# A change to a kernel

A Trainium2 kernel in Tile for eight cores. Each change is traced through the code before it is run; then its result is given, and at the end why.

## The inputs

From the reference program:

~~~python
kernel_name = 'mk_adaln_d1_jaxref_r8_ad3f20'
_drawn_inputs = setup_float32
def setup_float32(seed: int=0):
    np.random.seed(seed)
    _w = jnp.asarray
    def _L0_attn_setup():
        import jax, jax.numpy as jnp
        import numpy as np
        NUM_HEADS = 16
        LN_EPS = 1e-05
        key = jax.random.key(0)
        ks = jax.random.split(key, 5)
        B, S, E = (4, 128, 128)
        x = jax.random.normal(ks[0], (B, S, E), dtype=jnp.float32)
        Wq = jax.random.normal(ks[1], (E, E), dtype=jnp.float32) * E ** (-0.5)
        Wk = jax.random.normal(ks[2], (E, E), dtype=jnp.float32) * E ** (-0.5)
        Wv = jax.random.normal(ks[3], (E, E), dtype=jnp.float32) * E ** (-0.5)
        Wo = jax.random.normal(ks[4], (E, E), dtype=jnp.float32) * E ** (-0.5)
        gamma = jnp.ones((E,), dtype=jnp.float32)
        beta = jnp.zeros((E,), dtype=jnp.float32)
        return {'x': x, 'Wq': Wq, 'Wk': Wk, 'Wv': Wv, 'Wo': Wo, 'gamma': gamma, 'beta': beta}
    _L0_attn_in = _L0_attn_setup()
    def _L0_ffn_setup():
        import jax, jax.numpy as jnp
        import numpy as np
        E, K = (8, 2)
        key = jax.random.key(0)
        ks = jax.random.split(key, 5)
        B, S, H, I = (2, 128, 128, 512)
        scale_h = 1.0 / np.sqrt(H)
        scale_i = 1.0 / np.sqrt(I)
        return {'hidden_states': jax.random.normal(ks[0], (B, S, H), jnp.float32), 'conf_w': jax.random.normal(ks[1], (E, H), jnp.float32) * 0.1 * scale_h, 'conf_b': jnp.zeros((E,), jnp.float32), 'gate_w': jax.random.normal(ks[2], (E, I, H), jnp.float32) * scale_h, 'up_w': jax.random.normal(ks[3], (E, I, H), jnp.float32) * scale_h, 'down_w': jax.random.normal(ks[4], (E, H, I), jnp.float32) * scale_i, 'wealth': jnp.ones((E,), jnp.float32)}
    _L0_ffn_in = _L0_ffn_setup()
    _L0_c = _w((lambda *s: np.random.randn(*s).astype(np.float32) * 0.05)(8, 128))
    _L0_wmod = _w((lambda *s: np.random.randn(*s).astype(np.float32) * 0.05)(128, 6 * 128) * 128 ** (-0.5))
    _d = {'L0_attn_x': _L0_attn_in['x'], 'L0_attn_Wq': _L0_attn_in['Wq'], 'L0_attn_Wk': _L0_attn_in['Wk'], 'L0_attn_Wv': _L0_attn_in['Wv'], 'L0_attn_Wo': _L0_attn_in['Wo'], 'L0_attn_gamma': _L0_attn_in['gamma'], 'L0_attn_beta': _L0_attn_in['beta'], 'L0_ffn_conf_w': _L0_ffn_in['conf_w'], 'L0_ffn_conf_b': _L0_ffn_in['conf_b'], 'L0_ffn_gate_w': _L0_ffn_in['gate_w'], 'L0_ffn_up_w': _L0_ffn_in['up_w'], 'L0_ffn_down_w': _L0_ffn_in['down_w'], 'L0_ffn_wealth': _L0_ffn_in['wealth'], 'L0_c': _L0_c, 'L0_wmod': _L0_wmod}
    _x0 = _d['L0_attn_x']
    _d['L0_attn_x'] = jax.random.normal(jax.random.fold_in(jax.random.key(0), 1), (8, 512, 128), dtype=_x0.dtype)
    del _x0
    return _d
def setup_float32(seed=0):
    import zlib
    import numpy as np
    out = dict(_drawn_inputs(seed))
    spreads = {'L0_attn_gamma': (1.0, 0.2),
     'L0_attn_beta': (0.0, 0.33),
     'L0_ffn_conf_b': (0.0, 0.1),
     'L0_ffn_wealth': (1.0, 0.2)}
    factors = {}
    for name, (base, spread) in spreads.items():
        noise = np.random.default_rng([zlib.crc32(name.encode()), seed]).standard_normal(out[name].shape)
        drawn = base * np.exp(spread * noise) if base else spread * noise
        out[name] = jnp.asarray(drawn.astype(out[name].dtype))
    for name, factor in factors.items():
        out[name] = (out[name] * factor).astype(out[name].dtype)
    return out
def setup_inputs():
    return {k: jnp.asarray(v).astype(jnp.bfloat16) for k, v in setup_float32(0).items()}
~~~

## The kernel

This version passes the check below.

~~~python
import concourse.bass as bass
import concourse.tile as tile
from concourse import mybir
F32 = mybir.dt.float32
BF = mybir.dt.bfloat16
AF = mybir.ActivationFunctionType
OP = mybir.AluOpType
AX = mybir.AxisListType
CORES = ("core_a", "core_b", "hbm")
GROUP = [list(range(8))]
EPS = 1e-5
SCALE = 8 ** -0.5
LOW = -3.0e38
def input_shard_spec():
    return {
        "L0_attn_x": (CORES, None, None),
        "L0_c": (CORES, None),
        "L0_ffn_gate_w": (CORES, None, None),
        "L0_ffn_up_w": (CORES, None, None),
        "L0_ffn_down_w": (CORES, None, None),
    }
def kernel(tc, ins, outs):
    nc = tc.nc
    V, S, T, G = nc.vector, nc.scalar, nc.tensor, nc.gpsimd
    out = outs[0]
    x_d = ins["L0_attn_x"]
    with tc.sbuf_pool(name="cst", bufs=1) as cst, tc.sbuf_pool(name="wk", bufs=3) as wk, \
            tc.psum_pool(name="sc", bufs=2) as scp, tc.psum_pool(name="one", bufs=1) as onep:
        def t(shape, dt, name):
            return cst.tile(shape, dt, name=name)
        def load(shape, name, src, eng=nc.sync):
            tl = t(shape, BF, name)
            eng.dma_start(out=tl[:], in_=src)
            return tl
        x_b = t([128, 4, 128], BF, "x_b")
        xv = x_d[0].rearrange("(t p) e -> p t e", p=128)
        wmod = t([128, 768], BF, "wmod")
        nc.sync.dma_start(out=x_b[:, 0], in_=xv[:, 0])
        c_col = load([128, 1], "c_col", ins["L0_c"][:, :].rearrange("o p -> p o"), nc.scalar)
        S.preload_act_table_set("exp_and_others")
        nc.sync.dma_start(out=wmod[:, 0:256], in_=ins["L0_wmod"][:, 0:256])
        nc.sync.dma_start(out=x_b[:, 1:4], in_=xv[:, 1:4])
        raw = {n: load([128, 128], "raw" + n, ins["L0_attn_" + n][:, :]) for n in ("Wk", "Wq", "Wv")}
        nc.sync.dma_start(out=wmod[:, 256:768], in_=ins["L0_wmod"][:, 256:768])
        raw["Wo"] = load([128, 128], "rawWo", ins["L0_attn_Wo"][:, :])
        gam = load([128, 1], "gam", ins["L0_attn_gamma"][:].unsqueeze(1))
        bet = load([128, 1], "bet", ins["L0_attn_beta"][:].unsqueeze(1))
        cw = load([8, 128], "cw", ins["L0_ffn_conf_w"][:, :])
        gw = load([128, 4, 128], "gw", ins["L0_ffn_gate_w"][0].rearrange("(p c) h -> p c h", c=4))
        uw = load([128, 4, 128], "uw", ins["L0_ffn_up_w"][0].rearrange("(p c) h -> p c h", c=4))
        dw = load([128, 128, 4], "dw", ins["L0_ffn_down_w"][0].rearrange("h (p c) -> h p c", c=4))
        cb_row = load([1, 8], "cb_row", ins["L0_ffn_conf_b"][:].unsqueeze(0))
        wl = load([128, 8], "wl", ins["L0_ffn_wealth"][:].unsqueeze(0).broadcast_to([128, 8]))
        hT = t([128, 512], BF, "hT")
        WT = {n: t([128, 128], BF, n + "T") for n in ("Wq", "Wk", "Wv", "Wo", "Wg", "Wc")}
        QT = t([128, 512], BF, "QT")
        KT = t([128, 4, 512], BF, "KT")
        mine = t([128, 1536], BF, "mine")
        every = t([128, 8, 1536], BF, "every")
        bw = t([128, 128], F32, "bw")
        xb = t([128, 4, 128], F32, "xb")
        x1 = t([128, 4, 128], F32, "x1")
        h2T = t([128, 512], BF, "h2T")
        hcT = t([128, 8, 512], BF, "hcT")
        cmb = t([128, 4, 8], BF, "cmb")
        cwT = t([128, 8], BF, "cwT")
        wlh = t([128, 8], F32, "wlh")
        gbb = t([128, 128], F32, "gbb")
        mod = t([128, 6], F32, "mod")
        ca1 = t([128, 1], F32, "ca1")
        cb1 = t([128, 1], F32, "cb1")
        ga = t([128, 1], F32, "ga")
        sb = t([128, 1], F32, "sb")
        sil = t([128, 1], BF, "sil")
        sg = t([128, 1], F32, "sg")
        ident = t([128, 128], BF, "ident")
        mhalf = t([128, 4], F32, "mhalf")
        m16 = t([128, 16], F32, "m16")
        hm = t([128, 4], F32, "hm")
        Vp = t([128, 4, 16, 9], BF, "Vp")
        ones1 = t([1, 128], BF, "ones1")
        top = t([128, 8], F32, "top")
        cent = t([128, 128], BF, "cent")
        rs1 = t([128, 4], F32, "rs1")
        mv1 = t([128, 4, 2], F32, "mv1")
        st1 = t([128, 4, 6], F32, "st1")
        obank = onep.tile([128, 2, 256], F32, name="O")
        def rstd(rs, var, n):
            G.tensor_scalar(out=rs, in0=var, scalar1=EPS, scalar2=None, op0=OP.add)
            G.tensor_tensor(out=rs, in0=rs, in1=mhalf[:, 0:n], op=OP.pow)
        z1 = t([128, 4, 128], BF, "z1")
        def norm1(eng, b):
            eng.tensor_scalar(out=z1[:, b], in0=x_b[:, b], scalar1=mv1[:, b, 0:1], scalar2=rs1[:, b:b + 1],
                              op0=OP.subtract, op1=OP.mult)
        def select(tile_, op, fill, base, pattern, cm):
            G.affine_select(out=tile_, in_=tile_, compare_op=op, fill=fill, base=base, pattern=pattern, channel_multiplier=cm)
        def clampgate(dst, src, n, nm):
            m = t([128, n], F32, "cg" + nm)
            s = t([128, n], F32, "cs" + nm)
            V.tensor_scalar(out=m[:], in0=src, scalar1=-1.0, scalar2=0.5, op0=OP.mult, op1=OP.max)
            V.tensor_scalar(out=s[:], in0=src, scalar1=0.0, scalar2=0.5, op0=OP.is_ge, op1=OP.subtract)
            V.tensor_tensor(out=m[:], in0=src, in1=m[:], op=OP.max)
            V.tensor_tensor(out=dst, in0=m[:], in1=s[:], op=OP.mult)
        def tok(b):
            return slice(b * 128, (b + 1) * 128)
        def qkv(b, tr, banks):
            sl = tok(b)
            zps = onep.tile([128, 128], BF, name=tr)
            T.transpose(out=zps[:], in_=z1[:, b], identity=ident[:])
            V.tensor_scalar(out=hT[:, sl], in0=zps[:], scalar1=ca1[:], scalar2=mod[:, 0:1], op0=OP.mult, op1=OP.add)
            yield
            if len(banks) == 3:
                kp, qp, vp = (onep.tile([128, 128], F32, name=n)[:] for n in banks)
            else:
                ps = onep.tile([128, 3, 128], F32, name=banks[0])
                kp, qp, vp = (ps[:, i] for i in range(3))
            T.matmul(out=kp, lhsT=WT["Wk"][:], rhs=hT[:, sl], start=True, stop=True)
            T.matmul(out=qp, lhsT=WT["Wq"][:], rhs=hT[:, sl], start=True, stop=True)
            T.matmul(out=vp, lhsT=hT[:, sl], rhs=WT["Wv"][:], start=True, stop=True)
            V.tensor_tensor(out=KT[:, :, sl], in0=kp.unsqueeze(1).broadcast_to([128, 4, 128]),
                            in1=hm[:].unsqueeze(2).broadcast_to([128, 4, 128]), op=OP.mult)
            (S.copy if b == 0 else V.tensor_copy)(out=QT[:, sl], in_=qp)
            yield
            V.tensor_copy(out=Vp[:, b, :, 0:8], in_=vp.rearrange("p (d h) -> p h d", h=16))
        def soft(qb):
            O = obank[:, qb % 2, 0:144].rearrange("p (h d) -> p h d", d=9)
            rec = wk.tile([128, 16], F32, name="rec")
            V.reciprocal(out=rec[:], in_=O[:, :, 8])
            a = wk.tile([128, 16, 8], BF, name="a", bufs=4)
            V.tensor_tensor(out=a[:], in0=O[:, :, 0:8], in1=rec[:].unsqueeze(2).broadcast_to([128, 16, 8]), op=OP.mult)
            return a
        def chain(qb, a):
            sl = tok(qb)
            ms = "m1" if qb == 1 else "m0"
            af = a[:].rearrange("p h d -> p (h d)")
            zp2 = onep.tile([128, 128], BF, name=ms)
            T.transpose(out=zp2[:], in_=af, identity=ident[:])
            st2 = wk.tile([128, 6], F32, name="st2")
            V.bn_stats(out=st2[:], in_=af)
            mv2 = wk.tile([128, 2], F32, name="mv2")
            V.bn_aggr(out=mv2[:], in_=st2[:])
            rs2 = wk.tile([128, 1], F32, name="rs2")
            rstd(rs2[:], mv2[:, 1:2], 1)
            lnT = wk.tile([128, 128], BF, name="lnT")
            V.tensor_copy(out=lnT[:], in_=zp2[:])
            yield
            ops = onep.tile([128, 128], F32, name=ms)
            T.matmul(out=ops[:], lhsT=lnT[:], rhs=WT["Wc"][:], start=True, stop=True)
            V.scalar_tensor_tensor(out=x1[:, qb], in0=ops[:], scalar=rs2[:], in1=xb[:, qb], op0=OP.mult, op1=OP.add)
            st3 = wk.tile([128, 6], F32, name="st3")
            V.bn_stats(out=st3[:], in_=x1[:, qb])
            mv3 = wk.tile([128, 2], F32, name="mv3")
            V.bn_aggr(out=mv3[:], in_=st3[:])
            rs3 = wk.tile([128, 1], F32, name="rs3")
            rstd(rs3[:], mv3[:, 1:2], 1)
            yield
            z3 = wk.tile([128, 128], BF, name="z3")
            V.tensor_scalar(out=z3[:], in0=x1[:, qb], scalar1=mv3[:, 0:1], scalar2=rs3[:], op0=OP.subtract, op1=OP.mult)
            yield
            zp3 = onep.tile([128, 128], BF, name=ms)
            T.transpose(out=zp3[:], in_=z3[:], identity=ident[:])
            V.tensor_scalar(out=h2T[:, sl], in0=zp3[:], scalar1=cb1[:], scalar2=sb[:], op0=OP.mult, op1=OP.add)
            yield
            lps = onep.tile([128, 8], F32, name=ms)
            T.matmul(out=lps[:], lhsT=h2T[:, sl], rhs=cwT[:], start=True, stop=False)
            T.matmul(out=lps[:], lhsT=ones1[:], rhs=cb_row[:], start=False, stop=True)
            yield
            th = wk.tile([128, 8], F32, name="th")
            S.activation(out=th[:], in_=lps[:], func=AF.Tanh, scale=0.5)
            bid = wk.tile([128, 8], F32, name="bid")
            V.scalar_tensor_tensor(out=bid[:], in0=th[:], scalar=1.0, in1=wlh[:], op0=OP.add, op1=OP.mult)
            m8 = wk.tile([128, 8], F32, name="m8")
            V.max(out=m8[:], in_=bid[:])
            mid = wk.tile([128, 1], F32, name="mid")
            V.tensor_scalar(out=mid[:], in0=m8[:, 0:1], scalar1=m8[:, 1:2], scalar2=-0.5, op0=OP.add, op1=OP.mult)
            V.tensor_copy(out=top[:, 0:2], in_=m8[:, 0:2])
            rep = wk.tile([128, 8], F32, name="rep")
            V.match_replace(out=rep[:], in_to_replace=top[:], in_values=bid[:], imm_value=LOW)
            yield
            tw = wk.tile([128, 8], F32, name="tw")
            S.activation(out=tw[:], in_=bid[:], func=AF.Tanh, bias=mid[:])
            V.tensor_scalar(out=rep[:], in0=rep[:], scalar1=LOW / 2, scalar2=0.5, op0=OP.is_le, op1=OP.mult)
            V.scalar_tensor_tensor(out=cmb[:, qb], in0=tw[:], scalar=1.0, in1=rep[:], op0=OP.add, op1=OP.mult)
            yield
            for q in range(2):
                bps = onep.tile([128, 4, 128], F32, name=ms)
                for e in range(4):
                    T.matmul(out=bps[:, e], lhsT=cmb[:, qb, 4 * q + e:4 * q + e + 1].broadcast_to([128, 128]), rhs=ident[:],
                             start=True, stop=True)
                V.tensor_tensor(out=hcT[:, 4 * q:4 * q + 4, sl], in0=bps[:], in1=h2T[:, sl].unsqueeze(1).broadcast_to([128, 4, 128]),
                                op=OP.mult)
                yield
        def expert_weights():
            for i, src in enumerate((lambda c: gw[:, c, :], lambda c: uw[:, c, :], lambda c: dw[:, :, c])):
                ps = onep.tile([128, 512], BF, name="w")
                for c in range(4):
                    T.transpose(out=ps[:, c * 128:(c + 1) * 128], in_=src(c), identity=ident[:])
                V.tensor_copy(out=mine[:, i * 512:(i + 1) * 512], in_=ps[:])
                yield
            with tc.collective(replica_groups=GROUP, shared_outs=[every[:]], sems=1) as cc:
                (recv,) = cc.sems
                cc.remote_dma_broadcast_einops(every[:], mine[:], remote_sem=recv, repeat="R p f -> S p R f")
                cc.wait_inc(recv, 16, acquire=[every[:]])
        def out_weights():
            mps = onep.tile([128, 4], F32, name="m1")
            for k in range(4):
                T.matmul(out=mps[:, k:k + 1], lhsT=wmod[:, (k + 2) * 128:(k + 3) * 128], rhs=sil[:], start=True, stop=True)
            V.tensor_copy(out=mod[:, 2:6], in_=mps[:])
            V.tensor_scalar(out=cb1[:], in0=mod[:, 4:5], scalar1=0.5, scalar2=1.0, op0=OP.mult, op1=OP.add)
            V.tensor_scalar(out=sb[:], in0=mod[:, 3:4], scalar1=0.5, scalar2=None, op0=OP.mult)
            clampgate(ga[:], mod[:, 2:3], 1, "a")
            V.tensor_scalar(out=raw["Wo"][:], in0=raw["Wo"][:], scalar1=ga[:], scalar2=None, op0=OP.mult)
            yield
            ps = onep.tile([128, 2, 128], BF, name="m1")
            T.transpose(out=ps[:, 0], in_=raw["Wo"][:], identity=ident[:])
            T.transpose(out=ps[:, 1, 0:8], in_=cw[:], identity=ident[0:8, 0:8])
            V.tensor_copy(out=WT["Wo"][:], in_=ps[:, 0])
            V.tensor_copy(out=cwT[:], in_=ps[:, 1, 0:8])
            V.tensor_scalar(out=WT["Wg"][:], in0=WT["Wo"][:], scalar1=gam[:], scalar2=None, op0=OP.mult)
            yield
            ps = onep.tile([128, 3, 128], F32, name="m1")
            T.matmul(out=ps[:, 0], lhsT=cent[:], rhs=WT["Wg"][:], start=True, stop=True)
            T.matmul(out=ps[:, 1], lhsT=bet[:].broadcast_to([128, 128]), rhs=WT["Wo"][:], start=True, stop=True)
            T.matmul(out=ps[:, 2], lhsT=sil[:].broadcast_to([128, 128]), rhs=wmod[:, 640:768], start=True, stop=True)
            V.tensor_copy(out=WT["Wc"][:], in_=ps[:, 0])
            V.tensor_copy(out=bw[:], in_=ps[:, 1])
            G.tensor_tensor(out=xb[:], in0=x_b[:], in1=bw[:].unsqueeze(1).broadcast_to([128, 4, 128]), op=OP.add)
            V.tensor_copy(out=gbb[:], in_=ps[:, 2])
            V.tensor_scalar(out=wlh[:], in0=wl[:], scalar1=0.5, scalar2=None, op0=OP.mult)
        queue = []
        def tick():
            for gen in queue[:]:
                if next(gen, "end") == "end":
                    queue.remove(gen)
        def finish(gen):
            for _ in gen:
                pass
        units = [(qb, kb, hh) for qb in range(4) for kb in [qb] + list(range(qb)) for hh in range(2)]
        scores, probs, souts = {}, {}, {}
        def score(k):
            if k >= len(units):
                return
            qb, kb, hh = units[k]
            sp = scores[k] = scp.tile([128, 2, 4, 128], F32, name="sc")
            for r in range(4):
                for jj in range(2):
                    j = 2 * hh + jj
                    T.matmul(out=sp[:, jj, r], lhsT=KT[32 * j:32 * j + 32, r, tok(kb)], rhs=QT[32 * j:32 * j + 32, tok(qb)],
                             start=True, stop=True)
        def expo(k):
            qb, kb, hh = units[k]
            P = probs[k] = wk.tile([128, 8, 128], BF, name="P", bufs=5)
            S.activation(out=P[:], in_=scores[k][:].rearrange("p a b q -> p (a b) q"), func=AF.Exp)
            if kb == qb:
                select(P[:], OP.is_ge, 0.0, 0, [[0, 8], [1, 128]], -1)
        def pv(k, half):
            if k < 0 or k >= len(units):
                return
            qb, kb, hh = units[k]
            O = obank[:, qb % 2, 0:144].rearrange("p (h d) -> p h d", d=9)
            first = kb == qb and hh == 0
            last = (k + 1 == len(units) or units[k + 1][0] != qb)
            for i in range(4 * half, 4 * half + 4):
                h = 8 * hh + i
                T.matmul(out=O[:, h], lhsT=probs[k][:, i], rhs=Vp[:, kb, h], start=(first and i == 0), stop=last,
                         skip_group_check=True)
            if last and half == 1:
                souts[qb] = soft(qb)
                queue.append(chain(qb, souts[qb]))
        hids, ffns, ys = {}, {}, {}
        def gateup(k):
            if k >= 32:
                return
            g, e = divmod(k, 8)
            if k % 3 == 0:
                gt, ut = (onep.tile([128, 4, 128], F32, name=n)[:] for n in ("w", "m1"))
            else:
                gu = scp.tile([128, 2, 4, 128], F32, name="sc")
                gt, ut = gu[:, 0], gu[:, 1]
            ffns[k] = (gt, ut)
            for c in range(4):
                T.matmul(out=gt[:, c], lhsT=every[:, e, c * 128:(c + 1) * 128], rhs=h2T[:, tok(g)], start=True, stop=True)
            for c in range(4):
                T.matmul(out=ut[:, c], lhsT=every[:, e, 512 + c * 128:512 + (c + 1) * 128], rhs=hcT[:, e, tok(g)],
                         start=True, stop=True)
        def hidden(k):
            if k >= 32:
                return
            gt, ut = ffns[k]
            sg_ = wk.tile([128, 4, 128], BF, name="sg_")
            S.activation(out=sg_[:], in_=gt, func=AF.Silu)
            hid = hids[k] = wk.tile([128, 4, 128], BF, name="hid")
            V.tensor_tensor(out=hid[:], in0=ut, in1=sg_[:], op=OP.mult)
        def down(k):
            if k < 0:
                return
            g, e = divmod(k, 8)
            if e == 0:
                ys[g] = obank[:, 0, 0:128] if g % 2 == 0 else onep.tile([128, 128], F32, name="m0")[:]
            y = ys[g]
            for c in range(4):
                T.matmul(out=y, lhsT=hids[k][:, c], rhs=every[:, e, 1024 + c * 128:1024 + (c + 1) * 128],
                         start=(e == 0 and c == 0), stop=(e == 7 and c == 3), skip_group_check=True)
            if e == 7:
                yg = wk.tile([128, 128], F32, name="yg")
                V.tensor_tensor(out=yg[:], in0=y, in1=gbb[:], op=OP.mult)
                res = wk.tile([128, 128], BF, name="res")
                V.tensor_tensor(out=res[:], in0=yg[:], in1=x1[:, g], op=OP.add)
                allr = t([128, 8, 128], BF, "allr%d" % g)
                with tc.collective(replica_groups=GROUP, shared_outs=[allr[:]], sems=1) as cc:
                    (recv2,) = cc.sems
                    cc.remote_dma_broadcast_einops(allr[:], res[:], remote_sem=recv2, repeat="R p f -> S p R f")
                    cc.wait_inc(recv2, 16, acquire=[allr[:]])
                nc.sync.dma_start(out=out[:, tok(g), :].rearrange("r p e -> p r e"), in_=allr[:])
        E = mybir.EngineType
        with tc.manual_schedule(engines={E.PE, E.Activation, E.DVE, E.Pool}):
            zer = t([128, 512], BF, "zer")
            V.memset(zer[:], 0.0)
            warm = onep.tile([128, 512], F32, name="m0")
            for _ in range(7):
                T.matmul(out=warm[:], lhsT=zer[:, 0:128], rhs=zer[:], start=True, stop=True)
            V.memset(ident[:], 0.0)
            V.memset(m16[:], SCALE)
            V.memset(mhalf[:], -0.5)
            select(ident[:], OP.not_equal, 1.0, 0, [[-1, 128]], 1)
            select(m16[:], OP.is_ge, 0.0, 0, [[-8, 16]], 1)
            select(m16[:], OP.is_ge, 0.0, 7, [[8, 16]], -1)
            G.memset(ones1[:], 1.0)
            G.memset(top[:], LOW)
            G.memset(cent[:], -1.0 / 128)
            select(cent[:], OP.not_equal, 127.0 / 128, 0, [[-1, 128]], 1)
            V.memset(Vp[:], 1.0)
            V.tensor_reduce(out=hm[:], in_=m16[:].rearrange("p (j r) -> p r j", r=4), axis=AX.X, op=OP.add)
            S.activation(out=sg[:], in_=c_col[:], func=AF.Tanh, scale=0.5)
            def bn(b):
                V.bn_stats(out=st1[:, b], in_=x_b[:, b])
            def aggr(b):
                V.bn_aggr(out=mv1[:, b], in_=st1[:, b])
            bn(0)
            aggr(0)
            rstd(rs1[:, 0:1], mv1[:, 0:1, 1], 1)
            V.scalar_tensor_tensor(out=sil[:], in0=sg[:], scalar=1.0, in1=c_col[:], op0=OP.add, op1=OP.mult)
            mps = onep.tile([128, 2], F32, name="m0")
            for k in range(2):
                T.matmul(out=mps[:, k:k + 1], lhsT=wmod[:, k * 128:(k + 1) * 128], rhs=sil[:], start=True, stop=True)
            V.tensor_scalar(out=ca1[:], in0=mps[:, 1:2], scalar1=0.5, scalar2=1.0, op0=OP.mult, op1=OP.add)
            V.tensor_scalar(out=mod[:, 0:1], in0=mps[:, 0:1], scalar1=0.5, scalar2=None, op0=OP.mult)
            bn(1)
            norm1(V, 0)
            aggr(1)
            rstd(rs1[:, 1:2], mv1[:, 1:2, 1], 1)
            wpa = scp.tile([128, 2, 1024], BF, name="sc")
            wpb = scp.tile([128, 2, 1024], BF, name="sc")
            first = qkv(0, "w", ("m0", "m1", "w"))
            for i, n in enumerate(("Wk", "Wq")):
                T.transpose(out=wpa[:, i, 0:128], in_=raw[n][:], identity=ident[:])
                S.copy(out=WT[n][:], in_=wpa[:, i, 0:128])
            next(first)
            T.transpose(out=wpb[:, 0, 0:128], in_=raw["Wv"][:], identity=ident[:])
            S.copy(out=WT["Wv"][:], in_=wpb[:, 0, 0:128])
            bn(2)
            bn(3)
            next(first)
            score(0)
            norm1(V, 1)
            finish(first)
            aggr(2)
            aggr(3)
            rstd(rs1[:, 2:4], mv1[:, 2:4, 1], 2)
            second = qkv(1, "m0", ("m1",))
            next(second)
            score(1)
            expo(0)
            finish(second)
            norm1(V, 2)
            norm1(V, 3)
            score(2)
            expo(1)
            queue += [out_weights(), qkv(2, "w", ("w",))]
            tick()
            for k in range(2, len(units)):
                n = len(units) - 1
                if k + 1 < len(units):
                    score(k + 1)
                else:
                    gateup(0)
                expo(k)
                pv(k - 2, 0)
                pv(k - 2, 1)
                tick()
                if k == 3:
                    queue.append(qkv(3, "w", ("w",)))
                if k == 5:
                    queue.append(expert_weights())
            pv(n - 1, 0)
            pv(n - 1, 1)
            hidden(0)
            gateup(1)
            pv(n, 0)
            pv(n, 1)
            hidden(1)
            tick()
            clampgate(gbb[:], gbb[:], 128, "b")
            gateup(2)
            for k in range(0, 32):
                hidden(k + 2)
                down(k)
                gateup(k + 3)
                tick()
~~~

## The check

Each version is built for the chip and then run in the instruction-level simulator with its race detector on. The run must end, and the outputs must be finite and agree with the reference within bounds. A version can fail by a data race, a semaphore race, a deadlock, NaN or inf, wrong values, a read of memory that it has not written, or a refusal by the build. The simulator fills memory that was never written with NaN and refuses most reads of bytes that still belong to an earlier tile. Tile gives a tile its slot at its first write; tiles of one tag take their slots in the order in which the code first writes them, while other ready work may be reordered; a deadlock over slots is found when the kernel is built.

## Change 1, to the kernel above

~~~diff
--- before.py
+++ after.py
@@ -242,11 +242,11 @@
                 return
             qb, kb, hh = units[k]
             sp = scores[k] = scp.tile([128, 2, 4, 128], F32, name="sc")
-            for r in range(4):
-                for jj in range(2):
-                    j = 2 * hh + jj
-                    T.matmul(out=sp[:, jj, r], lhsT=KT[32 * j:32 * j + 32, r, tok(kb)], rhs=QT[32 * j:32 * j + 32, tok(qb)],
-                             start=True, stop=True)
+            for i in range(8):
+                j = i % 4
+                r = 2 * hh + i // 4
+                T.matmul(out=sp[:, j % 2, 2 * (j // 2) + i // 4], lhsT=KT[32 * j:32 * j + 32, r, tok(kb)],
+                         rhs=QT[32 * j:32 * j + 32, tok(qb)], start=True, stop=True)
         def expo(k):
             qb, kb, hh = units[k]
             P = probs[k] = wk.tile([128, 8, 128], BF, name="P", bufs=5)
@@ -261,7 +261,8 @@
             first = kb == qb and hh == 0
             last = (k + 1 == len(units) or units[k + 1][0] != qb)
             for i in range(4 * half, 4 * half + 4):
-                h = 8 * hh + i
+                j = 2 * (i % 4 // 2) + i // 4
+                h = 4 * j + 2 * hh + i % 2
                 T.matmul(out=O[:, h], lhsT=probs[k][:, i], rhs=Vp[:, kb, h], start=(first and i == 0), stop=last,
                          skip_group_check=True)
             if last and half == 1:
~~~

### Trace

1. Hunk list.
 - Hunk 1, in `score`: the loops over `r` and `jj` become `for i in range(8)` with `j = i % 4` and `r = 2 * hh + i // 4`. The output moves from `sp[:, jj, r]` to `sp[:, j % 2, 2 * (j // 2) + i // 4]`. It touches the two PSUM banks of an `sc` slot, and the rows of `KT` and `QT`.
 - Hunk 2, in `pv`: `h = 8 * hh + i` becomes `j = 2 * (i % 4 // 2) + i // 4` and `h = 4 * j + 2 * hh + i % 2`. It touches the columns of `O` in `obank`, and the head index of `Vp`.
 - No pool, tag, shape, semaphore or collective changes.

2. Which head does a (j, r) pair mean? `m16` keeps SCALE where 8h <= p <= 8h+7. `hm` is reduced through `"p (j r) -> p r j", r=4`, so `hm[p, r]` is SCALE where (p // 8) % 4 == r. `KT[32j:32j+32, r]` therefore holds only head 4j + r. In the old code, position 4*jj + r held head 4*(2hh + jj) + r, which equals 8hh + i.

3. Where does the new `score` put the heads? For hh = 0:
 - i=0: j=0, r=0, `sp[:,0,0]`, head 0.
 - i=1: j=1, r=0, `sp[:,1,0]`, head 4.
 - i=2: j=2, r=0, `sp[:,0,2]`, head 8.
 - i=3: j=3, r=0, `sp[:,1,2]`, head 12.
 - i=4: j=0, r=1, `sp[:,0,1]`, head 1.
 - i=5: j=1, r=1, `sp[:,1,1]`, head 5.
 - i=6: j=2, r=1, `sp[:,0,3]`, head 9.
 - i=7: j=3, r=1, `sp[:,1,3]`, head 13.

 All eight places are written once. For hh = 1, r is 2 and 3, so the heads are 2, 6, 10, 14, 3, 7, 11, 15. The two halves together cover 16 heads with no repeat. `expo` reads the whole tile, and every byte of it has been written.

4. Does `pv` read the same map? `expo` flattens `"p a b q -> p (a b) q"`, so position i is 4*(bank) + column.
 - Position 0: j=0, h=0 for hh=0, agreeing with `sp[:,0,0]`.
 - Position 1: j=0, h=1, agreeing with `sp[:,0,1]`.
 - Position 2: j=2, h=8, agreeing.
 - Position 3: j=2, h=9, agreeing.
 - Position 4: j = 0 + 1 = 1, h=4, agreeing with `sp[:,1,0]`.
 - Position 7: j=3, h=13, agreeing with `sp[:,1,3]`.
 - For hh=1, position 7: h = 12 + 2 + 1 = 15, agreeing with i=7, where j=3 and r=3.

 The index maps are inverses of each other, so wrong values from a head mix-up are ruled out.

5. Does the accumulation in `O` still open properly? `start=(first and i == 0)` fires at position 0 of the hh=0 unit with kb == qb, into head 0. It clears the bits of the bank, and each other head's first matmul finds its bit clear and overwrites. The hh=1 unit comes later in `units` and opens heads 2, 3, 6, 7 and so on the same way. The heads occupy disjoint nine-column ranges, and each matmul contracts over 128 partitions. The change of order inside `O` loses nothing.

6. Are the operands legal? `KT[32*j:...]` starts at 0, 32, 64 or 96, and `QT` starts at the same partition. Each output is 128 fp32 in one bank: `sp` is 2 x 4 x 128 x 4 bytes, so index 0 of dim 1 is one 2 KiB bank and index 1 is the other. `KT`'s second dim has four entries and r is at most 3. Nothing is out of range.

7. Which row tiles write which bank? Each matmul here has K = 32, so its row tile is given by the start partition 32*j.
 - Old code, hh=0: bank 0 receives only j=0 and bank 1 only j=1. For hh=1, bank 0 receives only j=2 and bank 1 only j=3. In each unit, a bank belonged to one row tile.
 - New code: bank j % 2 receives both j and j + 2. Bank 0 takes i=0 (rows 0-31), i=2 (rows 64-95), i=4 (rows 0-31) and i=6 (rows 64-95). Bank 1 takes row tiles 1 and 3.

 The output spans 128 partitions in each case, so all four quadrants of the bank are shared by the two row tiles.

8. Does something order i=0 before i=2? Both are TensorE instructions, with i=1 on rows 32-63 between them and no semaphore. The Trainium skill's TensorE page says that matmuls on different row groups run concurrently, with starts about 4 ns apart, while each one streams its 128 columns for at least 53 ns. Queue order gives start and end order, not exclusion. So i=0 and i=2 are both streaming into bank 0 of the slot, at columns 0-127 and 256-383. The same holds for i=1 with i=3, i=2 with i=4, and on to i=5 with i=7.

9. Is that overlap permitted when the columns are disjoint? The Trainium skill's PSUM page states that different row tiles may not access the same bank at the same time, that software must keep them apart, and that two such writes in one bank and quadrant raise the collision error at four or more fp32 columns per matmul. Here there are 128 columns. Disjoint columns do not help, because the collision goes by bank and quadrant.

10. Could Tile add the missing order? Its tracking serializes same-bank pairs of two different engines. A pair on TensorE gets queue order only, which is stated to be insufficient across row tiles. `T.matmul(out=sp[:, j % 2, ...` puts both row tiles into one tile, and no wait sits between them; `KT` and `QT` are only read.

11. Remaining places: can slots collide across units? `scp` has `bufs=2`, and consecutive units use different slots and hence different banks. A slot is rewritten only after `expo` has read it, as `S.activation(... in_=scores[k][:]...` is tracked across engines. `gateup` uses the tag with full 128-row matmuls, after that release. No deadlock arises, since the first-write order of the tags is unchanged.

12. Weighing. The index permutation is consistent and all operands are legal. The one fault is two row tiles writing one PSUM bank with nothing ordering them. It is met in `score(0)` at i=2 and repeats in every one of the 20 units. It lies in the instruction order itself, not in a rare schedule. The numbers might come out right in a simulator that lands writes in order, which leaves some chance of a pass if the detector did not watch row tiles. The forecast is a PSUM bank conflict reported at the first score unit.

Verdict before the run: it fails with a data race (chance of passing: 10 in 100).

### Result

The version failed with a data race.

~~~text
concourse.bass_interp.WorkerRaceCondition: Worker process crashed during simulation: 1 (exit code 1), 2 (exit code 1), 3 (exit code 1), 4 (exit code 1), 5 (exit code 1), 6 (exit code 1), 7 (exit code 1), 8 (exit code 1)
Worker 1 raised bass_rust.PsumBankConflict: PSUM bank conflict (core 0): PE WRITE(sc_244) and the earlier PE WRITE(sc_244) both use PSUM bank 0, partitions 0-31, and nothing orders them: the earlier instruction is PE instruction #34 and engine PE is only synchronized with PE instructions through #30. PSUM collision: two Tensor Engine matmuls from different row tiles (stationary operands at SBUF partitions 0 and 64, tiling mode 32x128) write the same PSUM bank quadrant (partitions 0-127 and 0-127) without ordering. The PE array runs different row tiles of one tiling mode concurrently; on trn2 t [cut]
Prior Instruction I-245 :  PE Matmult wait:S[Activation_88]>=5 out=[dt.float32@sc_244_set:[[1024, 128], [1, 128]]] in=[dt.bfloat16@QT_146_set:[[512, 32], [1, 128]], dt.bfloat16@KT_147_set:[[2048, 32], [1, 128]]] start_tensor_calc=True stop_tensor_calc=True tile_size=(32, 128) tile_position=(0, 0) ldweights=False  layer=timed_kernel
Current Instruction I-247 :  PE Matmult out=[dt.float32@sc_244_set+256:[[1024, 128], [1, 128]]] in=[dt.bfloat16@QT_146_set+32768:[[512, 32], [1, 128]], dt.bfloat16@KT_147_set+131072:[[2048, 32], [1, 128]]] start_tensor_calc=True stop_tensor_calc=True tile_size=(32, 128) tile_position=(64, 0) ldweights=False  layer=timed_kernel
Prior Instruction Traceback:
File "kernel.py", line 365, in kernel
score(0)
File "kernel.py", line 248, in score
T.matmul(out=sp[:, j % 2, 2 * (j // 2) + i // 4], lhsT=KT[32 * j:32 * j + 32, r, tok(kb)],
~~~

## Trying a fix

Steps 7 to 9 found it: I-245 is i=0 at tile_position (0, 0), I-247 is i=2 at (64, 0), both in bank 0 of sc_244. Cycling four row tiles needs four banks, hence both `sc` slots; `pv` must then return to the matching head map.

~~~diff
--- before.py
+++ after.py
@@ -239,12 +239,13 @@
         scores, probs, souts = {}, {}, {}
         def score(k):
-            if k >= len(units):
+            if k >= len(units) or k % 2 == 1:
                 return
             qb, kb, hh = units[k]
-            sp = scores[k] = scp.tile([128, 2, 4, 128], F32, name="sc")
-            for i in range(8):
+            for u in (k, k + 1):
+                scores[u] = scp.tile([128, 2, 4, 128], F32, name="sc")
+            for i in range(16):
                 j = i % 4
-                r = 2 * hh + i // 4
-                T.matmul(out=sp[:, j % 2, 2 * (j // 2) + i // 4], lhsT=KT[32 * j:32 * j + 32, r, tok(kb)],
+                r = i // 4
+                T.matmul(out=scores[k + j // 2][:, j % 2, r], lhsT=KT[32 * j:32 * j + 32, r, tok(kb)],
                          rhs=QT[32 * j:32 * j + 32, tok(qb)], start=True, stop=True)
         def expo(k):
@@ -262,6 +263,5 @@
             last = (k + 1 == len(units) or units[k + 1][0] != qb)
             for i in range(4 * half, 4 * half + 4):
-                j = 2 * (i % 4 // 2) + i // 4
-                h = 4 * j + 2 * hh + i % 2
+                h = 8 * hh + i
                 T.matmul(out=O[:, h], lhsT=probs[k][:, i], rhs=Vp[:, kb, h], start=(first and i == 0), stop=last,
                          skip_group_check=True)
@@ -376,15 +376,15 @@
             norm1(V, 2)
             norm1(V, 3)
+            expo(1)
             score(2)
-            expo(1)
             queue += [out_weights(), qkv(2, "w", ("w",))]
             tick()
             for k in range(2, len(units)):
                 n = len(units) - 1
+                expo(k)
                 if k + 1 < len(units):
                     score(k + 1)
                 else:
                     gateup(0)
-                expo(k)
                 pv(k - 2, 0)
                 pv(k - 2, 1)
~~~

Each even call scores both halves of one (qb, kb): row tiles 0 to 3 write the four banks of two `sc` slots, one row tile per bank. Units number 20, all in pairs. The new risk is slot release: a pair needs both earlier tiles read, so `expo` now precedes `score`, leaving every dependency backward in the code. The PSUM total stays at eight banks. A pass is likely. Chance of passing: 88 in 100.

The patched version passed the check.

The pass confirms that no two unordered row tiles meet in one bank and that paired scoring with `h = 8 * hh + i` gives right values; the patched version was not run on a chip. It cures the fault and keeps the four-way cycling, but gives up the new head map and most of the overlap of the next scores with `expo(k)`, since a pair needs both slots. `score(1)` is now an empty call. No run tested the `expo` reordering alone.

## Why change 1 failed

The deciding rule comes from the Trainium skill's PSUM page: matmuls from different row tiles may not write one bank × quadrant at the same time, disjoint columns or not, and software must order them. Before the change, `j = 2 * hh + jj` with `sp[:, jj, r]` gave each bank a single row tile per unit. A chip would be expected to report the collision too; this kernel was not run on a chip.

The trace in hindsight. Steps 7 to 10 decided it, and they hold: two row tiles per bank, concurrent streaming, no help from disjoint columns, and no wait added between two TensorE matmuls.

Step 12 left open whether the detector watches row tiles; the result settles that it does. The head maps of steps 3 and 4 agree when recounted, but no run confirms them: the failing version stopped in `score(0)`, and the patched version went back to `h = 8 * hh + i`.

To carry over. When matmuls with a contraction under 128 rows are reordered or their outputs moved, list the operands' start partition beside the PSUM bank of each one: two row tiles of one tiling mode writing the same bank × quadrant need an order between them, even in disjoint columns and on one queue.
